# Rescheduling of the start and tail of the fused quantised-matmul and routed-LoRA kernel: split first load, first-row-tile scale on VectorE, reordered middle, and a third residual buffer for the last tile

A Trainium2 kernel in raw Bass, reviewed for correctness before it was run.

## The reference

~~~python
import numpy as np
import jax
import jax.numpy as jnp
def _softmax(x, axis=-1):
    return jax.nn.softmax(x, axis=axis)
def _gelu(x):
    return jax.nn.gelu(x, approximate=True)
def _silu(x):
    return jax.nn.silu(x)
def _sigmoid(x):
    return jax.nn.sigmoid(x)
def _layernorm(x, axis=-1, eps=1e-05):
    m = jnp.mean(x, axis=axis, keepdims=True)
    v = jnp.var(x, axis=axis, keepdims=True)
    return (x - m) / jnp.sqrt(v + eps)
def _scatter_add(tgt, idx, src, axis=0):
    return tgt.at[idx].add(src)
def _segment_sum(src, seg, n):
    return jax.ops.segment_sum(src, seg, n)
kernel_name = 'mk_xattn_ffn_d1_seqx_r4_7d979f'
def setup_inputs(seed: int=0):
    np.random.seed(seed)
    _w = jnp.asarray
    def _rec_inputs():
        import jax
        import jax.numpy as jnp
        _rk = jax.random.key(seed)
        x = -0.000125 + 0.9999 * jax.random.normal(jax.random.fold_in(_rk, 1), (2, 512, 1024), jnp.float32)
        _lenS = 512 - jax.random.randint(jax.random.fold_in(_rk, 7), (2,), 0, max(1, 512 // 4) + 1, jnp.int32)
        _lenS2 = 1024 - jax.random.randint(jax.random.fold_in(_rk, 8), (2,), 0, max(1, 1024 // 4) + 1, jnp.int32)
        _ctx_4096P = jax.random.normal(jax.random.fold_in(_rk, 11), (2, 16, 1024), jnp.float32)
        _ctx_4096c = jax.random.dirichlet(jax.random.fold_in(_rk, 511), 0.3 * jnp.ones((16,), jnp.float32), (2, 1024))
        _ctx_4096t = jnp.einsum('bsk,bkd->bsd', _ctx_4096c, _ctx_4096P)
        _ctx_4096t = _ctx_4096t * jax.lax.rsqrt(jnp.mean(jnp.square(_ctx_4096t)) + 1e-12) * 0.953939
        ctx_4096 = -5.72187e-05 + 0.999849 * (_ctx_4096t + 0.3 * jax.random.normal(jax.random.fold_in(_rk, 611), (2, 1024, 1024), jnp.float32))
        return (x, ctx_4096)
    x, ctx_4096 = _rec_inputs()
    def _L0_xattn_setup():
        import jax, jax.numpy as jnp
        import numpy as np
        QMIN = 0.0
        QMAX = 255.0
        def fake_quant(x, scale, zp):
            s = scale.reshape(())
            z = zp.reshape(())
            q = jnp.clip(jnp.round(x / s + z), QMIN, QMAX)
            return (q - z) * s
        key = jax.random.key(seed)
        k1, k2 = jax.random.split(key)
        B, M, K, N = (4, 512, 1024, 1024)
        x1 = jax.random.normal(k1, (B, M, K), dtype=jnp.float32)
        x2 = jax.random.normal(k2, (B, K, N), dtype=jnp.float32)
        x1_scale = jnp.full((1,), 8.0 / 255.0, dtype=jnp.float32)
        x1_zp = jnp.full((1,), 128.0, dtype=jnp.float32)
        x2_scale = jnp.full((1,), 8.0 / 255.0, dtype=jnp.float32)
        x2_zp = jnp.full((1,), 128.0, dtype=jnp.float32)
        return {'x1': x1, 'x2': x2, 'x1_scale': x1_scale, 'x1_zp': x1_zp, 'x2_scale': x2_scale, 'x2_zp': x2_zp}
    _L0_xattn_all = _L0_xattn_setup()
    _L0_xattn_in = {k: v for k, v in _L0_xattn_all.items() if k in ('x1_scale', 'x1_zp', 'x2_scale', 'x2_zp')}
    del _L0_xattn_all
    def _L0_ffn_setup():
        import jax, jax.numpy as jnp
        import numpy as np
        R = 16
        LORA_ALPHA = 16
        SCALING = LORA_ALPHA / R
        key = jax.random.key(seed)
        kx, kr, ka = jax.random.split(key, 3)
        B, S, D, DO, E = (4, 512, 1024, 1024, 8)
        x = jax.random.normal(kx, (B, S, D), dtype=jnp.float32)
        bound_r = 1.0 / np.sqrt(D)
        route_w = jax.random.uniform(kr, (E, D), jnp.float32, -bound_r, bound_r)
        bound_a = 1.0 / np.sqrt(D)
        A = jax.random.uniform(ka, (E, R, D), jnp.float32, -bound_a, bound_a)
        kb = jax.random.fold_in(key, 7)
        Bw = jax.random.normal(kb, (E, DO, R), dtype=jnp.float32) * 0.02
        return {'x': x, 'route_w': route_w, 'A': A, 'Bw': Bw}
    _L0_ffn_all = _L0_ffn_setup()
    _L0_ffn_in = {k: v for k, v in _L0_ffn_all.items() if k in ('route_w', 'A', 'Bw')}
    del _L0_ffn_all
    return {'x': x, 'ctx_4096': ctx_4096, 'L0_xattn_x1_scale': _L0_xattn_in['x1_scale'], 'L0_xattn_x1_zp': _L0_xattn_in['x1_zp'], 'L0_xattn_x2_scale': _L0_xattn_in['x2_scale'], 'L0_xattn_x2_zp': _L0_xattn_in['x2_zp'], 'L0_ffn_route_w': _L0_ffn_in['route_w'], 'L0_ffn_A': _L0_ffn_in['A'], 'L0_ffn_Bw': _L0_ffn_in['Bw']}
def reference(x, ctx_4096, L0_xattn_x1_scale, L0_xattn_x1_zp, L0_xattn_x2_scale, L0_xattn_x2_zp, L0_ffn_route_w, L0_ffn_A, L0_ffn_Bw):
    import jax
    import jax.numpy as jnp
    def _L0_xattn_ref(x1, x2, x1_scale, x1_zp, x2_scale, x2_zp):
        import jax, jax.numpy as jnp
        import numpy as np
        QMIN = 0.0
        QMAX = 255.0
        def fake_quant(x, scale, zp):
            s = scale.reshape(())
            z = zp.reshape(())
            q = jnp.clip(jnp.round(x / s + z), QMIN, QMAX)
            return (q - z) * s
        q1 = fake_quant(x1, x1_scale, x1_zp)
        q2 = fake_quant(x2, x2_scale, x2_zp)
        return jnp.matmul(q1, q2)
    def _L0_ffn_ref(x, route_w, A, Bw):
        import jax, jax.numpy as jnp
        import numpy as np
        R = 16
        LORA_ALPHA = 16
        SCALING = LORA_ALPHA / R
        logits = jnp.einsum('bsd,ed->bse', x, route_w)
        topk_v, topk_idx = jax.lax.top_k(logits, 1)
        E = logits.shape[-1]
        route_weight = jax.nn.one_hot(topk_idx[..., 0], E, dtype=logits.dtype) * topk_v
        h = jnp.einsum('bsd,erd->bser', x, A)
        wh = route_weight[..., None] * h
        out = jnp.einsum('bser,eor->bso', wh, Bw) * SCALING
        return out
    x = x + _L0_xattn_ref(_layernorm(x, axis=-1), ctx_4096, L0_xattn_x1_scale, L0_xattn_x1_zp, L0_xattn_x2_scale, L0_xattn_x2_zp)
    x = x + _L0_ffn_ref(_layernorm(x, axis=-1), L0_ffn_route_w, L0_ffn_A, L0_ffn_Bw)
    return x
_drawn_inputs = setup_inputs
def setup_inputs(seed=0):
    import zlib
    import numpy as np
    out = dict(_drawn_inputs(seed))
    spreads = {}
    factors = {'L0_ffn_route_w': 8.0, 'L0_ffn_A': 8.0, 'L0_ffn_Bw': 8.0}
    for name, (base, spread) in spreads.items():
        noise = np.random.default_rng([zlib.crc32(name.encode()), seed]).standard_normal(out[name].shape)
        drawn = base * np.exp(spread * noise) if base else spread * noise
        out[name] = jnp.asarray(drawn.astype(out[name].dtype))
    for name, factor in factors.items():
        out[name] = (out[name] * factor).astype(out[name].dtype)
    return out
~~~

## The kernel before

This version passed the check below.

~~~python
from contextlib import ExitStack
import concourse.bass as bass
from concourse import mybir
ALU = mybir.AluOpType
ACT = mybir.ActivationFunctionType
F32 = mybir.dt.float32
BF16 = mybir.dt.bfloat16
I16 = mybir.dt.int16
F32R = mybir.dt.float32r
U8 = mybir.dt.uint8
U32 = mybir.dt.uint32
I32 = mybir.dt.int32
P = 128
EPS = 1e-5
QMAX = 255.0
def build(nc, x, ctx_in, given_in, w_in, b_in, out):
    B, S, D = x.shape
    N = ctx_in.shape[2]
    ER = b_in.shape[0]
    T = B * S // P
    K = D // P
    H = 512
    W = w_in.shape[1] // K
    E = W - ER
    R = ER // E
    assert ER == P and N == 2 * H and D == N and T == 8 and K == 8 and B == 2 and E == 8
    x_dram = x.rearrange("b s d -> (b s) d").rearrange("(t p) d -> t p d", p=P)
    out_dram = out.rearrange("b s d -> (b s) d").rearrange("(t p) d -> t p d", p=P)
    ctx_dram = ctx_in.rearrange("b (j c p) n -> b j p c n", p=P, c=2)
    with ExitStack() as stack:
        def sb(name, shape, dt):
            return stack.enter_context(nc.sbuf_tensor(name, shape, dt))
        def bank(name, shape, dt):
            return stack.enter_context(nc.psum_tensor(name, shape, dt))
        def sem(name):
            return stack.enter_context(nc.semaphore(name))
        x_all = sb("x_all", [P, T, D], F32)
        ctx_f = sb("ctx_f", [P, B, K, N], F32)
        ctx_r = sb("ctx_r", [P, 2, N], I16)
        ctx_rp = sb("ctx_rp", [P, 4, N], I16)
        q2 = sb("q2", [P, B * K, N], BF16)
        q1_u8 = sb("q1_u8", [P, 2, D], U8)
        a1 = sb("a1", [P, 2, D], BF16)
        a1T = sb("a1T", [P, 2, K, P], BF16)
        x2 = sb("x2", [P, 3, N], F32)
        x2T = sb("x2T", [P, 2, K, P], F32)
        squares = sb("squares", [P, N], BF16)
        wT = sb("wT", [P, K, W], F32)
        bT = sb("bT", [P, N], F32)
        b_hi = sb("b_hi", [P, N], F32R)
        b_lo = sb("b_lo", [P, N], F32R)
        w_fold = sb("w_fold", [P, 7, W], F32)
        w_sum = sb("w_sum", [P, W], F32)
        lh = sb("lh", [P, 2, W], F32)
        wh = sb("wh", [P, ER], F32)
        whT_hi = sb("whT_hi", [P, P], F32R)
        whT_lo = sb("whT_lo", [P, P], F32R)
        ident = sb("ident", [P, P], F32)
        ident_b = sb("ident_b", [P, P], BF16)
        ones = sb("ones", [P, P], F32)
        expert = sb("expert", [P, ER], F32)
        stats = sb("stats", [P, 12], F32)
        mean_var = sb("mean_var", [P, 2], F32)
        ln1 = sb("ln1", [P, 8, T], F32)
        scale1 = sb("scale1", [P, T], F32)
        shift1 = sb("shift1", [P, T], F32)
        a1_sum = sb("a1_sum", [P, T], F32)
        ln2 = sb("ln2", [P, 8, T], F32)
        top8 = sb("top8", [P, 8], F32)
        top_at = sb("top_at", [P, 8], U32)
        given = sb("given", [P, 4], F32)
        zi_u8 = sb("zi_u8", [P, 1], U8)
        fixed = sb("fixed", [P, 9], F32)
        rest = sb("rest", [P, 3, P], BF16)
        rest_f = sb("rest_f", [P, 2, P], F32)
        flag = sb("flag", [P, 1], I32)
        g_s1, g_z1, g_s2, g_z2 = (given[:, i:i + 1] for i in range(4))
        r_s1, r_s2, zi1, neg_zi1, f1, k_f1, s12, neg_s12z2, neg_s12 = (fixed[:, i:i + 1] for i in range(9))
        MEAN, VAR, INV, ROOT, E1, E2, E3, NSCALE = range(8)
        SUM0, SUM1, NMEAN, SQSUM, VAR2, INV2, COEF, U = range(8)
        p_t1 = bank("p_t1", [P, K * P], BF16)
        p_main = bank("p_main", [P, 2, H], F32)
        p_t2 = bank("p_t2", [P, 2, H], F32)
        p_s2 = bank("p_s2", [P, H], F32)
        p_s3 = bank("p_s3", [P, 2, H], F32)
        p_whT = p_s2[:, 256:256 + P]
        given_landed = sem("given_landed")
        x_in = [sem(f"x_in{i}") for i in range(2)]
        ctx_sem = [sem(f"ctx_in{j}") for j in range(K // 2)]
        w_landed, b_landed = sem("w_landed"), sem("b_landed")
        const_set, const_ready = sem("const_set"), sem("const_ready")
        fixed_ready, rest_ready = sem("fixed_ready"), sem("rest_ready")
        dve_step, pool_step = sem("dve_step"), sem("pool_step")
        inv1_ready, root_ready, ln1_ready = sem("inv1_ready"), sem("root_ready"), sem("ln1_ready")
        q1_ready, a1_ready, t1_done, a1T_ready = sem("q1_ready"), sem("a1_ready"), sem("t1_done"), sem("a1T_ready")
        pool_rounded, q2_ready = sem("pool_rounded"), sem("q2_ready")
        pool_clipped = sem("pool_clipped")
        main_done, x2_ready, t2_done, x2T_ready = sem("main_done"), sem("x2_ready"), sem("t2_done"), sem("x2T_ready")
        mean2_ready, sq_ready = sem("mean2_ready"), sem("sq_ready")
        s2_done, wh_ready, t3_done = sem("s2_done"), sem("wh_ready"), sem("t3_done")
        whT_hi_ready, whT_ready = sem("whT_hi_ready"), sem("whT_ready")
        s3_done, res_ready = sem("s3_done"), sem("res_ready")
        out_stored = [sem(f"out_stored{i}") for i in range(2)]
        last_stored = [sem(f"last_stored{i}") for i in range(4)]
        w_folded = sem("w_folded")
        w_sum_done, w_sum_ready, b_hi_ready, b_lo_ready = sem("w_sum_done"), sem("w_sum_ready"), sem("b_hi_ready"), sem("b_lo_ready")
        block = stack.enter_context(nc.Block())
        POOL_ROUNDS = ((0, 3), (0, 5)) + tuple((1, k) for k in range(K))
        READ_AT = (4, 6) + tuple(K + k + 1 for k in range(K))
        @block.sync
        def _(sp):
            def load_x(t):
                if t >= 2:
                    sp.wait_ge(x_in[t % 2], 16 * (t // 2))
                sp.dma_start(x_all[:, t, :], x_dram[t]).then_inc(x_in[t % 2], 16)
            def load_ctx(b, j):
                if b:
                    sp.wait_ge(ctx_sem[j], 16)
                sp.dma_start(ctx_f[:, b, 2 * j:2 * j + 2, :], ctx_dram[b, j]).then_inc(ctx_sem[j], 16)
            load_x(0)
            load_x(1)
            for j in range(3):
                load_ctx(0, j)
            load_x(2)
            load_ctx(0, 3)
            sp.dma_start(wT[:, :, :], w_in.rearrange("p (k w) -> p k w", w=W)).then_inc(w_landed, 16)
            load_x(3)
            sp.dma_start(bT[:, :], b_in).then_inc(b_landed, 16)
            load_x(4)
            for j in range(3):
                load_ctx(1, j)
            load_x(5)
            load_ctx(1, 3)
            load_x(6)
            load_x(7)
            with sp.Fori(0, T // 2 - 1) as i:
                for j in range(2):
                    sp.wait_ge(res_ready, 4 * i + 2 * j + 2)
                    sp.dma_start(out_dram[bass.ds(2 * i + j, 1)].rearrange("a p d -> p a d"), x_all[:, bass.ds(2 * i + j, 1), :]).then_inc(out_stored[j], 16)
            for t in range(T - 2, T):
                for h in range(2):
                    sp.wait_ge(res_ready, 2 * t + h + 1)
                    sp.dma_start(out_dram[t][:, H * h:H * h + H], x_all[:, t, H * h:H * h + H]).then_inc(last_stored[2 * (t % 2) + h], 16)
            for h in range(2):
                sp.wait_ge(out_stored[h], 16 * (T // 2 - 1))
            for stored in last_stored:
                sp.wait_ge(stored, 16)
        @block.gpsimd
        def _(pool):
            steps = [0]
            def link(ins):
                steps[0] += 1
                ins.then_inc(pool_step, 1)
                pool.wait_ge(pool_step, steps[0])
            nc.gpsimd.memset(ident_b[:, :], 0.0).then_inc(const_set, 1)
            nc.gpsimd.memset(ident[:, :], 0.0).then_inc(const_set, 1)
            for n, m in enumerate((ident_b, ident)):
                pool.wait_ge(const_set, n + 1)
                nc.gpsimd.affine_select(out=m[:, :], in_=m[:, :], compare_op=ALU.not_equal, fill=1.0, base=0,
                                        pattern=[[-1, P]], channel_multiplier=1).then_inc(const_ready, 1)
            nc.gpsimd.memset(ones[:, :], 1.0).then_inc(const_ready, 1)
            nc.gpsimd.iota(expert[:, :], [[1, E], [0, R]], base=0, channel_multiplier=0,
                           allow_small_or_imprecise_dtypes=True).then_inc(const_ready, 1)
            def ln1_finish(t):
                def col(i):
                    return ln1[:, i, t:t + 1]
                pool.wait_ge(root_ready, t + 1)
                link(nc.gpsimd.tensor_tensor(col(E1), col(ROOT), col(ROOT), ALU.mult))
                link(nc.gpsimd.tensor_tensor(col(E2), col(E1), col(VAR), ALU.mult))
                link(nc.gpsimd.tensor_scalar(col(E3), col(E2), 0.5, -1.5, ALU.mult, ALU.add))
                link(nc.gpsimd.tensor_scalar(col(NSCALE), col(E3), col(ROOT), r_s1, ALU.mult, ALU.mult))
                nc.gpsimd.tensor_scalar(scale1[:, t:t + 1], col(NSCALE), -1.0, 1.0, ALU.mult, ALU.mult)
                nc.gpsimd.tensor_scalar(shift1[:, t:t + 1], col(NSCALE), col(MEAN), g_z1,
                                        ALU.mult, ALU.add).then_inc(ln1_ready, 1)
            def round_ctx(n):
                b, k = POOL_ROUNDS[n]
                pool.wait_ge(ctx_sem[k // 2], 16 * (b + 1))
                if n >= 4:
                    pool.wait_ge(q2_ready, READ_AT[n - 4])
                nc.gpsimd.tensor_scalar(ctx_rp[:, n % 4, :], ctx_f[:, b, k, :], r_s2, g_z2, ALU.mult, ALU.add).then_inc(pool_rounded, 1)
            pool.wait_ge(fixed_ready, 1)
            ln1_finish(0)
            ln1_finish(1)
            round_ctx(0)
            round_ctx(1)
            ln1_finish(2)
            pool.wait_ge(w_landed, 16)
            link(nc.gpsimd.tensor_tensor(w_fold[:, 0:4, :], wT[:, 0:4, :], wT[:, 4:8, :], ALU.add))
            link(nc.gpsimd.tensor_tensor(w_fold[:, 4:6, :], w_fold[:, 0:2, :], w_fold[:, 2:4, :], ALU.add))
            nc.gpsimd.tensor_tensor(w_fold[:, 6, :], w_fold[:, 4, :], w_fold[:, 5, :], ALU.add).then_inc(w_folded, 1)
            ln1_finish(3)
            for n in range(2, 2 + K):
                round_ctx(n)
                if n == 3:
                    ln1_finish(4)
            ln1_finish(5)
            ln1_finish(6)
            ln1_finish(7)
        @block.scalar
        def _(act):
            def ln1_root(t):
                act.wait_ge(inv1_ready, t + 1)
                nc.scalar.activation(ln1[:, ROOT, bass.ds(t, 1)], ln1[:, INV, bass.ds(t, 1)], ACT.Sqrt).then_inc(root_ready, 1)
            def quantise(t):
                quantise_u8(t)
                centre(t)
            def quantise_u8(t):
                p = t % 2
                act.wait_ge(ln1_ready, t + 1)
                nc.scalar.activation(q1_u8[:, bass.ds(p, 1), :], x_all[:, bass.ds(t, 1), :], ACT.Identity,
                                     scale=scale1[:, bass.ds(t, 1)], bias=shift1[:, bass.ds(t, 1)]).then_inc(q1_ready, 1)
            def centre(t):
                p = t % 2
                act.wait_ge(q1_ready, t + 1)
                nc.scalar.activation(a1[:, bass.ds(p, 1), :], q1_u8[:, bass.ds(p, 1), :], ACT.Identity, bias=neg_zi1,
                                     accum_out=a1_sum[:, bass.ds(t, 1)]).then_inc(a1_ready, 1)
            def copy_a1T(t):
                act.wait_ge(t1_done, t + 1)
                nc.scalar.copy(a1T[:, bass.ds(t % 2, 1), :, :].rearrange("p a k m -> p (a k m)"), p_t1[:, :]).then_inc(a1T_ready, 1)
            def copy_x2T(t, h):
                act.wait_ge(t2_done, 2 * t + h + 1)
                nc.scalar.copy(x2T[:, bass.ds(t % 2, 1), 4 * h:4 * h + 4, :].rearrange("p a k m -> p (a k m)"), p_t2[:, h, :]).then_inc(x2T_ready, 1)
            def square(t, buffer=None):
                act.wait_ge(mean2_ready, t + 1)
                nc.scalar.activation(squares[:, :], x2[:, bass.ds(t if buffer is None else buffer, 1), :].rearrange("p a n -> p (a n)"), ACT.Square,
                                     bias=ln2[:, NMEAN, bass.ds(t, 1)], accum_out=ln2[:, SQSUM, bass.ds(t, 1)]).then_inc(sq_ready, 1)
            def copy_whT(t):
                act.wait_ge(t3_done, t + 1)
                nc.scalar.copy(whT_hi[:, :], p_whT).then_inc(whT_hi_ready, 1)
            act.dma_start(given[:, :], given_in.rearrange("(a b) -> a b", a=1).broadcast_to([P, 4])).then_inc(given_landed, 16)
            ln1_root(0)
            act.wait_ge(fixed_ready, 1)
            ln1_root(1)
            quantise(0)
            quantise_u8(1)
            copy_a1T(0)
            centre(1)
            copy_a1T(1)
            ln1_root(2)
            quantise(2)
            ln1_root(3)
            act.wait_ge(main_done, 2)
            copy_a1T(2)
            copy_x2T(0, 0)
            copy_x2T(0, 1)
            square(0)
            act.wait_ge(b_landed, 16)
            nc.scalar.copy(b_hi[:, :], bT[:, :]).then_inc(b_hi_ready, 1)
            quantise(3)
            ln1_root(4)
            copy_x2T(1, 0)
            copy_x2T(1, 1)
            copy_whT(0)
            act.wait_ge(main_done, 4)
            copy_a1T(3)
            square(1)
            quantise(4)
            def period(t, buffer):
                act.wait_ge(s3_done, 2 * t - 4)
                copy_x2T(t - 1, 0)
                copy_whT(t - 2)
                copy_x2T(t - 1, 1)
                square(t - 1, buffer)
                ln1_root(t + 2)
                act.wait_ge(main_done, 2 * t)
                copy_a1T(t + 1)
                quantise(t + 2)
            with act.Fori(3, 6) as t:
                period(t, 1 + t % 2)
            for t in range(6, T + 1):
                act.wait_ge(s3_done, 2 * t - 4)
                copy_x2T(t - 1, 0)
                if t < 8:
                    copy_whT(t - 2)
                copy_x2T(t - 1, 1)
                if t == 8:
                    copy_whT(6)
                square(t - 1, 1 + t % 2)
                if t == 6:
                    act.wait_ge(main_done, 2 * t)
                    copy_a1T(t + 1)
            act.wait_ge(s3_done, 14)
            copy_whT(7)
        @block.vector
        def _(dve):
            class Steps:
                n = 0
                loop = 0
            def link(ins):
                Steps.n += 1
                ins.then_inc(dve_step, 1)
                dve.wait_ge(dve_step, Steps.loop + Steps.n)
            def mark(ins):
                Steps.n += 1
                ins.then_inc(dve_step, 1)
            def seen():
                dve.wait_ge(dve_step, Steps.loop + Steps.n)
            tt, ts, stt = nc.vector.tensor_tensor, nc.vector.tensor_scalar, nc.vector.scalar_tensor_tensor
            dve.wait_ge(given_landed, 16)
            nc.vector.reciprocal(r_s1, g_s1)
            nc.vector.tensor_copy(zi_u8[:, :], g_z1)
            link(tt(s12, g_s1, g_s2, ALU.mult))
            nc.vector.reciprocal(r_s2, g_s2)
            nc.vector.tensor_copy(zi1, zi_u8[:, :])
            link(ts(neg_zi1, zi_u8[:, :], -1.0, None, ALU.mult))
            tt(f1, g_z1, zi1, ALU.subtract)
            stt(out=neg_s12z2, in0=s12, scalar=-1.0, in1=g_z2, op0=ALU.mult, op1=ALU.mult).then_inc(fixed_ready, 1)
            def half_stats(t, h):
                return nc.vector.bn_stats(stats[:, 6 * h:6 * h + 6], x_all[:, bass.ds(t, 1), H * h:H * h + H].rearrange("p a d -> p (a d)"))
            def mean_and_var(t):
                link(nc.vector.bn_aggr(mean_var[:, :], stats[:, :]))
                ts(ln1[:, MEAN, bass.ds(t, 1)], mean_var[:, 0:1], 1.0, None, ALU.mult)
                link(ts(ln1[:, VAR, bass.ds(t, 1)], mean_var[:, 1:2], EPS, None, ALU.add))
                nc.vector.reciprocal(ln1[:, INV, bass.ds(t, 1)], ln1[:, VAR, bass.ds(t, 1)]).then_inc(inv1_ready, 1)
            def ln1_stats(t):
                dve.wait_ge(x_in[t % 2], 16 * (t // 2 + 1))
                half_stats(t, 0)
                link(half_stats(t, 1))
                mean_and_var(t)
            def round_clip(b, k, r, done):
                link(ts(ctx_r[:, r, :], ctx_f[:, b, k, :], r_s2, g_z2, ALU.mult, ALU.add))
                ts(q2[:, b * K + k, :], ctx_r[:, r, :], QMAX, 0.0, ALU.min, ALU.max).then_inc(done, 1)
            def finish_clip(n):
                b, k = POOL_ROUNDS[n]
                dve.wait_ge(pool_rounded, n + 1)
                ts(q2[:, b * K + k, :], ctx_rp[:, n % 4, :], QMAX, 0.0, ALU.min, ALU.max).then_inc(q2_ready, 1)
            ln1_stats(0)
            ln1_stats(1)
            dve.wait_ge(ctx_sem[0], 16)
            round_clip(0, 0, 0, q2_ready)
            round_clip(0, 1, 1, q2_ready)
            dve.wait_ge(const_ready, 4)
            ts(k_f1, f1, float(D), None, ALU.mult)
            ts(flag[:, :], f1, 0.0, None, ALU.not_equal)
            link(ts(rest_f[:, 0, :], ones[:, :], f1, -1.0, ALU.mult, ALU.mult))
            link(nc.vector.tensor_copy(rest[:, 0, :], rest_f[:, 0, :]))
            link(tt(rest_f[:, 1, :], rest_f[:, 0, :], rest[:, 0, :], ALU.subtract))
            link(nc.vector.tensor_copy(rest[:, 1, :], rest_f[:, 1, :]))
            link(tt(rest_f[:, 0, :], rest_f[:, 1, :], rest[:, 1, :], ALU.subtract))
            nc.vector.tensor_copy(rest[:, 2, :], rest_f[:, 0, :]).then_inc(rest_ready, 1)
            dve.wait_ge(ctx_sem[1], 16)
            dve.wait_ge(q2_ready, 2)
            round_clip(0, 2, 0, q2_ready)
            finish_clip(0)
            dve.wait_ge(ctx_sem[2], 16)
            round_clip(0, 4, 1, q2_ready)
            finish_clip(1)
            ln1_stats(2)
            dve.wait_ge(ctx_sem[3], 16)
            dve.wait_ge(q2_ready, 3)
            round_clip(0, 6, 0, q2_ready)
            dve.wait_ge(q2_ready, 5)
            round_clip(0, 7, 1, q2_ready)
            ln1_stats(3)
            def col(i, t):
                return ln2[:, i, bass.ds(t, 1)]
            def half(buffer, h):
                return x2[:, bass.ds(buffer, 1), H * h:H * h + H].rearrange("p a d -> p (a d)")
            def join_main(t, h, buffer, product=p_main):
                dve.wait_ge(main_done, 2 * t + h + 1)
                stt(out=half(buffer, h), in0=product[:, h, :], scalar=s12,
                    in1=x_all[:, bass.ds(t, 1), H * h:H * h + H].rearrange("p a d -> p (a d)"), op0=ALU.mult, op1=ALU.add,
                    accum_out=col(SUM0 + h, t)).then_inc(x2_ready, 1)
            def mean2(t):
                dve.wait_ge(x2_ready, 2 * t + 2)
                ts(col(NMEAN, t), col(SUM0, t), col(SUM1, t), -1.0 / N, ALU.add, ALU.mult).then_inc(mean2_ready, 1)
            def offset(t):
                ts(col(U, t), a1_sum[:, bass.ds(t, 1)], k_f1, neg_s12z2, ALU.subtract, ALU.mult)
            def pick(t, p_s2=p_s2):
                dve.wait_ge(sq_ready, t + 1)
                link(ts(col(VAR2, t), col(SQSUM, t), 1.0 / N, EPS, ALU.mult, ALU.add))
                dve.wait_ge(s2_done, t + 1)
                dve.wait_ge(mean2_ready, t + 1)
                link(stt(out=lh[:, 0, :], in0=w_sum[:, :], scalar=col(NMEAN, t), in1=p_s2[:, 0:W], op0=ALU.mult, op1=ALU.add))
                mark(nc.vector.reciprocal(col(INV2, t), col(VAR2, t)))
                link(nc.vector.max(top8[:, :], lh[:, 0, 0:E]))
                mark(ts(col(COEF, t), top8[:, 0:1], col(INV2, t), None, ALU.mult))
                link(nc.vector.max_index(top_at[:, :], top8[:, :], lh[:, 0, 0:E]))
                mark(stt(out=lh[:, 1, E:W], in0=expert[:, :], scalar=top_at[:, 0:1], in1=lh[:, 0, E:W], op0=ALU.is_equal, op1=ALU.mult))
            def weigh(t):
                seen()
                ts(wh[:, :], lh[:, 1, E:W], col(COEF, t), None, ALU.mult).then_inc(wh_ready, 1)
            def split_whT(t):
                dve.wait_ge(whT_hi_ready, t + 1)
                tt(whT_lo[:, :], p_whT, whT_hi[:, :].bitcast(F32), ALU.subtract).then_inc(whT_ready, 1)
            def finish(t, buffer, halves=(0, 1), product=p_s3):
                for h in halves:
                    dve.wait_ge(s3_done, 2 * t + h + 1)
                    stt(out=x_all[:, bass.ds(t, 1), H * h:H * h + H].rearrange("p a d -> p (a d)"), in0=product[:, h, :], scalar=col(U, t),
                        in1=half(buffer, h), op0=ALU.add, op1=ALU.add).then_inc(res_ready, 1)
            join_main(0, 0, 0)
            join_main(0, 1, 0)
            mean2(0)
            offset(0)
            dve.wait_ge(w_sum_done, 1)
            nc.vector.tensor_copy(w_sum[:, :], p_s2[:, 0:W]).then_inc(w_sum_ready, 1)
            join_main(1, 0, 1, p_s3)
            join_main(1, 1, 1, p_s3)
            mean2(1)
            offset(1)
            ln1_stats(4)
            dve.wait_ge(b_hi_ready, 1)
            tt(b_lo[:, :], bT[:, :], b_hi[:, :].bitcast(F32), ALU.subtract).then_inc(b_lo_ready, 1)
            join_main(2, 0, 2)
            dve.wait_ge(w_sum_ready, 1)
            pick(0)
            weigh(0)
            finish_clip(2)
            finish_clip(3)
            split_whT(0)
            join_main(2, 1, 2)
            mean2(2)
            finish_clip(4)
            finish_clip(5)
            pick(1)
            weigh(1)
            finish_clip(6)
            finish_clip(7)
            finish(0, 0)
            def period(t, p, finished, more=True):
                if more:
                    half_stats(t + 2, 0)
                split_whT(t - 2)
                if more:
                    link(half_stats(t + 2, 1))
                offset(t - 1)
                if more:
                    mean_and_var(t + 2)
                finish(t - 2, finished)
                if isinstance(t, int) and t == 3:
                    finish_clip(8)
                    finish_clip(9)
                dve.wait_ge(res_ready, 2 * t - 2)
                join_main(t, 0, p)
                pick(t - 1)
                join_main(t, 1, p)
                weigh(t - 1)
                mean2(t)
            dve.wait_ge(x_in[0], 16 * (T // 2))
            dve.wait_ge(x_in[1], 16 * (T // 2))
            period(3, 1, 1)
            LINKS = 10
            before = Steps.n
            for t in range(4, 6):
                pass
                period(t, 2 - t % 2, 2 - t % 2)
            pass
            pass
            period(6, 2, 2, more=False)
            split_whT(5)
            offset(6)
            finish(5, 1)
            dve.wait_ge(res_ready, 12)
            join_main(7, 0, 1)
            join_main(7, 1, 1)
            mean2(7)
            offset(7)
            pick(6)
            weigh(6)
            split_whT(6)
            pick(7, p_main[:, 0, :])
            weigh(7)
            finish(6, 2, (0,))
            split_whT(7)
            finish(6, 2, (1,))
            finish(7, 1, product=p_main)
        @block.tensor
        def _(pe):
            def transpose_a1(t, p):
                pe.wait_ge(a1_ready, t + 1)
                pe.wait_ge(a1T_ready, t)
                for k in range(K):
                    last = nc.tensor.transpose(p_t1[:, P * k:P * k + P], a1[:, p, P * k:P * k + P], ident_b[:, :])
                last.then_inc(t1_done, 1)
            def product(out, b, p, h, k):
                return nc.tensor.matmul(out[:, h, :], a1T[:, p, k, :], q2[:, bass.ds(b * K + k, 1), H * h:H * h + H].rearrange("p a n -> p (a n)"),
                                        start=(k == 0), stop=(k == K - 1))
            def add_rest(out, b, h):
                with nc.tensor.If(has_rest != 0):
                    for k in range(K):
                        for part in range(3):
                            nc.tensor.matmul(out[:, h, :], rest[:, part, :], q2[:, bass.ds(b * K + k, 1), H * h:H * h + H].rearrange("p a n -> p (a n)"),
                                             start=False, stop=False)
            def main(b, p, h, k0, k1):
                for k in range(k0, k1):
                    if k == K - 1:
                        add_rest(p_main, b, h)
                    last = product(p_main, b, p, h, k)
                if k1 == K:
                    last.then_inc(main_done, 1)
            def transpose_x2(t, p):
                pe.wait_ge(x2_ready, 2 * t + 2)
                for h in range(2):
                    for k in range(4 * h, 4 * h + 4):
                        last = nc.tensor.transpose(p_t2[:, h, P * (k % 4):P * (k % 4) + P], x2[:, p, P * k:P * k + P], ident[:, :])
                    last.then_inc(t2_done, 1)
            def logits_and_h(t, p, p_s2=p_s2, ks=range(K)):
                for k in ks:
                    if k % 4 == 0:
                        pe.wait_ge(x2T_ready, 2 * t + k // 4 + 1)
                    last = nc.tensor.matmul(p_s2[:, 0:W], x2T[:, p, k, :], wT[:, k, :], start=(k == 0), stop=(k == K - 1))
                if k == K - 1:
                    last.then_inc(s2_done, 1)
            def transpose_wh(t):
                pe.wait_ge(wh_ready, t + 1)
                nc.tensor.transpose(p_whT, wh[:, :], ident[:, :]).then_inc(t3_done, 1)
            def lora_out(t, out=p_s3):
                pe.wait_ge(whT_ready, t + 1)
                for h in range(2):
                    n = slice(H * h, H * h + H)
                    nc.tensor.matmul(out[:, h, :], whT_hi[:, :], b_hi[:, n], start=True, stop=False)
                    nc.tensor.matmul(out[:, h, :], whT_hi[:, :], b_lo[:, n], start=False, stop=False)
                    nc.tensor.matmul(out[:, h, :], whT_lo[:, :], b_hi[:, n], start=False, stop=True).then_inc(s3_done, 1)
            pe.wait_ge(const_ready, 4)
            transpose_a1(0, 0)
            pe.wait_ge(a1T_ready, 1)
            for k in range(4):
                pe.wait_ge(q2_ready, k + 1)
                for h in range(2):
                    product(p_main, 0, 0, h, k)
                if k == 2:
                    transpose_a1(1, 1)
            pe.wait_ge(a1T_ready, 2)
            for k in range(4):
                for h in range(2):
                    product(p_s3, 0, 1, h, k)
            pe.wait_ge(rest_ready, 1)
            has_rest = pe.value_load(flag[0:1, 0:1], min_val=0, max_val=1)
            for k in range(4, K):
                pe.wait_ge(q2_ready, k + 1)
                for p, out in enumerate((p_main, p_s3)):
                    for h in range(2):
                        if k == K - 1:
                            add_rest(out, 0, h)
                        last = product(out, 0, p, h, k)
                        if k == K - 1:
                            last.then_inc(main_done, 1)
            transpose_a1(2, 0)
            pe.wait_ge(w_folded, 1)
            nc.tensor.matmul(p_s2[:, 0:W], ones[:, :], w_fold[:, 6, :], start=True, stop=True).then_inc(w_sum_done, 1)
            transpose_x2(0, 0)
            pe.wait_ge(a1T_ready, 3)
            main(0, 0, 0, 0, K)
            pe.wait_ge(w_sum_ready, 1)
            logits_and_h(0, 0)
            pe.wait_ge(x2T_ready, 2)
            transpose_x2(1, 1)
            main(0, 0, 1, 0, 4)
            transpose_a1(3, 1)
            transpose_wh(0)
            main(0, 0, 1, 4, K)
            pe.wait_ge(whT_ready, 1)
            logits_and_h(1, 1)
            pe.wait_ge(b_lo_ready, 1)
            lora_out(0)
            def period(t, p, b, x2_buffer, more=True):
                pe.wait_ge(a1T_ready, t + 1)
                pe.wait_ge(x2_ready, 2 * t - 1)
                main(b, p, 0, 0, K)
                pe.wait_ge(x2T_ready, 2 * t - 2)
                transpose_x2(t - 1, x2_buffer)
                transpose_wh(t - 2)
                main(b, p, 1, 0, 4)
                pe.wait_ge(res_ready, 2 * t - 4)
                lora_out(t - 2)
                if more:
                    transpose_a1(t + 1, 1 - p)
                    logits_and_h(t - 1, 1 - p)
                main(b, p, 1, 4, K)
                if not more:
                    logits_and_h(t - 1, 1 - p)
            with pe.Fori(0, 2) as i:
                period(2 * i + 3, 1, i, 2)
                pe.wait_ge(q2_ready, 2 * K)
                period(2 * i + 4, 0, 1, 1)
            period(7, 1, 1, 2, more=False)
            pe.wait_ge(x2T_ready, 14)
            transpose_x2(7, 1)
            logits_and_h(7, 1, p_main[:, 0, :], range(4))
            transpose_wh(6)
            logits_and_h(7, 1, p_main[:, 0, :], range(4, K))
            pe.wait_ge(res_ready, 12)
            lora_out(6)
            transpose_wh(7)
            lora_out(7, p_main)
def kernel(**inputs):
    import numpy as _np
    import concourse.bacc as _bacc
    from concourse import mybir as _mybir
    from concourse.bass_utils import run_bass_kernel_spmd as _run
    a = {k: _np.asarray(v) for k, v in inputs.items()}
    experts, rank, d = a["L0_ffn_A"].shape
    k = d // 128
    w = _np.concatenate([a["L0_ffn_route_w"].T, a["L0_ffn_A"].reshape(experts * rank, d).T], axis=1)
    arrays = {
        "x": a["x"],
        "ctx": a["ctx_4096"],
        "given": _np.concatenate([a["L0_xattn_x1_scale"], a["L0_xattn_x1_zp"], a["L0_xattn_x2_scale"], a["L0_xattn_x2_zp"]]),
        "down": w.reshape(k, 128, w.shape[1]).transpose(1, 0, 2).reshape(128, k * w.shape[1]),
        "up": a["L0_ffn_Bw"].transpose(0, 2, 1).reshape(experts * rank, -1),
    }
    arrays = {f"in_{n}_dram": _np.ascontiguousarray(v) for n, v in arrays.items()}
    nc = _bacc.Bacc("TRN2", target_bir_lowering=False, num_devices=1)
    args = [nc.dram_tensor(n, v.shape, _mybir.dt.from_np(v.dtype), kind="ExternalInput").ap() for n, v in arrays.items()]
    args.append(nc.dram_tensor("out_0_dram", (2, 512, 1024), _mybir.dt.from_np(_np.dtype("float32")), kind="ExternalOutput").ap())
    build(nc, *args)
    return _run(nc, [arrays], core_ids=[0]).results[0]["out_0_dram"]
~~~

## The change

The change shortens the critical path at both ends of the kernel. The first row tile is loaded in two halves so its statistics start earlier, and its Newton step moves from GpSimd to VectorE. In the middle, tile 3's statistics move later and the first routing decision moves earlier. At the end, tile 7 uses the free `x2` buffer 0, its two halves are transposed separately, and tile 6's logits run between those transposes.

~~~diff
--- before.py
+++ after.py
@@ -84,8 +84,9 @@
         p_s2 = bank("p_s2", [P, H], F32)
         p_s3 = bank("p_s3", [P, 2, H], F32)
         p_whT = p_s2[:, 256:256 + P]
         given_landed = sem("given_landed")
+        x0_half = sem("x0_half")
         x_in = [sem(f"x_in{i}") for i in range(2)]
         ctx_sem = [sem(f"ctx_in{j}") for j in range(K // 2)]
         w_landed, b_landed = sem("w_landed"), sem("b_landed")
         const_set, const_ready = sem("const_set"), sem("const_ready")
@@ -116,9 +117,10 @@
             def load_ctx(b, j):
                 if b:
                     sp.wait_ge(ctx_sem[j], 16)
                 sp.dma_start(ctx_f[:, b, 2 * j:2 * j + 2, :], ctx_dram[b, j]).then_inc(ctx_sem[j], 16)
-            load_x(0)
+            sp.dma_start(x_all[:, 0, 0:H], x_dram[0][:, 0:H]).then_inc(x0_half, 16)
+            sp.dma_start(x_all[:, 0, H:D], x_dram[0][:, H:D]).then_inc(x_in[0], 16)
             load_x(1)
             for j in range(3):
                 load_ctx(0, j)
             load_x(2)
@@ -178,9 +180,9 @@
                 if n >= 4:
                     pool.wait_ge(q2_ready, READ_AT[n - 4])
                 nc.gpsimd.tensor_scalar(ctx_rp[:, n % 4, :], ctx_f[:, b, k, :], r_s2, g_z2, ALU.mult, ALU.add).then_inc(pool_rounded, 1)
             pool.wait_ge(fixed_ready, 1)
-            ln1_finish(0)
+            pool.wait_ge(ln1_ready, 1)
             ln1_finish(1)
             round_ctx(0)
             round_ctx(1)
             ln1_finish(2)
@@ -266,36 +268,38 @@
                 copy_a1T(t + 1)
                 quantise(t + 2)
             with act.Fori(3, 6) as t:
                 period(t, 1 + t % 2)
-            for t in range(6, T + 1):
+            for t in (6, 7):
                 act.wait_ge(s3_done, 2 * t - 4)
                 copy_x2T(t - 1, 0)
-                if t < 8:
-                    copy_whT(t - 2)
+                copy_whT(t - 2)
                 copy_x2T(t - 1, 1)
-                if t == 8:
-                    copy_whT(6)
                 square(t - 1, 1 + t % 2)
                 if t == 6:
-                    act.wait_ge(main_done, 2 * t)
-                    copy_a1T(t + 1)
+                    act.wait_ge(main_done, 12)
+                    copy_a1T(7)
+            copy_x2T(7, 0)
+            act.wait_ge(sq_ready, 7)
+            square(7, 0)
+            copy_x2T(7, 1)
+            act.wait_ge(s3_done, 12)
+            copy_whT(6)
             act.wait_ge(s3_done, 14)
             copy_whT(7)
         @block.vector
         def _(dve):
             class Steps:
                 n = 0
-                loop = 0
             def link(ins):
                 Steps.n += 1
                 ins.then_inc(dve_step, 1)
-                dve.wait_ge(dve_step, Steps.loop + Steps.n)
+                dve.wait_ge(dve_step, Steps.n)
             def mark(ins):
                 Steps.n += 1
                 ins.then_inc(dve_step, 1)
             def seen():
-                dve.wait_ge(dve_step, Steps.loop + Steps.n)
+                dve.wait_ge(dve_step, Steps.n)
             tt, ts, stt = nc.vector.tensor_tensor, nc.vector.tensor_scalar, nc.vector.scalar_tensor_tensor
             dve.wait_ge(given_landed, 16)
             nc.vector.reciprocal(r_s1, g_s1)
             nc.vector.tensor_copy(zi_u8[:, :], g_z1)
@@ -316,16 +320,31 @@
                 dve.wait_ge(x_in[t % 2], 16 * (t // 2 + 1))
                 half_stats(t, 0)
                 link(half_stats(t, 1))
                 mean_and_var(t)
+            def newton_0():
+                def c(i):
+                    return ln1[:, i, 0:1]
+                dve.wait_ge(root_ready, 1)
+                link(tt(c(E1), c(ROOT), c(ROOT), ALU.mult))
+                link(tt(c(E2), c(E1), c(VAR), ALU.mult))
+                link(ts(c(E3), c(E2), -0.5, 1.5, ALU.mult, ALU.add))
+                link(ts(scale1[:, 0:1], c(E3), c(ROOT), r_s1, ALU.mult, ALU.mult))
+                link(ts(c(NSCALE), scale1[:, 0:1], -1.0, None, ALU.mult))
+                ts(shift1[:, 0:1], c(NSCALE), c(MEAN), g_z1, ALU.mult, ALU.add).then_inc(ln1_ready, 1)
             def round_clip(b, k, r, done):
                 link(ts(ctx_r[:, r, :], ctx_f[:, b, k, :], r_s2, g_z2, ALU.mult, ALU.add))
                 ts(q2[:, b * K + k, :], ctx_r[:, r, :], QMAX, 0.0, ALU.min, ALU.max).then_inc(done, 1)
             def finish_clip(n):
                 b, k = POOL_ROUNDS[n]
                 dve.wait_ge(pool_rounded, n + 1)
                 ts(q2[:, b * K + k, :], ctx_rp[:, n % 4, :], QMAX, 0.0, ALU.min, ALU.max).then_inc(q2_ready, 1)
-            ln1_stats(0)
+            dve.wait_ge(x0_half, 16)
+            half_stats(0, 0)
+            dve.wait_ge(x_in[0], 16)
+            link(half_stats(0, 1))
+            mean_and_var(0)
+            newton_0()
             ln1_stats(1)
             dve.wait_ge(ctx_sem[0], 16)
             round_clip(0, 0, 0, q2_ready)
             round_clip(0, 1, 1, q2_ready)
@@ -350,9 +369,8 @@
             dve.wait_ge(q2_ready, 3)
             round_clip(0, 6, 0, q2_ready)
             dve.wait_ge(q2_ready, 5)
             round_clip(0, 7, 1, q2_ready)
-            ln1_stats(3)
             def col(i, t):
                 return ln2[:, i, bass.ds(t, 1)]
             def half(buffer, h):
                 return x2[:, bass.ds(buffer, 1), H * h:H * h + H].rearrange("p a d -> p (a d)")
@@ -391,26 +409,27 @@
             join_main(0, 0, 0)
             join_main(0, 1, 0)
             mean2(0)
             offset(0)
+            ln1_stats(3)
             dve.wait_ge(w_sum_done, 1)
             nc.vector.tensor_copy(w_sum[:, :], p_s2[:, 0:W]).then_inc(w_sum_ready, 1)
             join_main(1, 0, 1, p_s3)
             join_main(1, 1, 1, p_s3)
             mean2(1)
             offset(1)
             ln1_stats(4)
-            dve.wait_ge(b_hi_ready, 1)
-            tt(b_lo[:, :], bT[:, :], b_hi[:, :].bitcast(F32), ALU.subtract).then_inc(b_lo_ready, 1)
-            join_main(2, 0, 2)
             dve.wait_ge(w_sum_ready, 1)
             pick(0)
             weigh(0)
+            join_main(2, 0, 2)
+            split_whT(0)
+            dve.wait_ge(b_hi_ready, 1)
+            tt(b_lo[:, :], bT[:, :], b_hi[:, :].bitcast(F32), ALU.subtract).then_inc(b_lo_ready, 1)
+            join_main(2, 1, 2)
+            mean2(2)
             finish_clip(2)
             finish_clip(3)
-            split_whT(0)
-            join_main(2, 1, 2)
-            mean2(2)
             finish_clip(4)
             finish_clip(5)
             pick(1)
             weigh(1)
@@ -426,34 +445,29 @@
                 offset(t - 1)
                 if more:
                     mean_and_var(t + 2)
                 finish(t - 2, finished)
-                if isinstance(t, int) and t == 3:
+                if t == 3:
                     finish_clip(8)
                     finish_clip(9)
                 dve.wait_ge(res_ready, 2 * t - 2)
                 join_main(t, 0, p)
                 pick(t - 1)
                 join_main(t, 1, p)
                 weigh(t - 1)
                 mean2(t)
-            dve.wait_ge(x_in[0], 16 * (T // 2))
-            dve.wait_ge(x_in[1], 16 * (T // 2))
+            dve.wait_ge(x_in[1], 48)
             period(3, 1, 1)
-            LINKS = 10
-            before = Steps.n
-            for t in range(4, 6):
-                pass
-                period(t, 2 - t % 2, 2 - t % 2)
-            pass
-            pass
+            dve.wait_ge(x_in[0], 64)
+            dve.wait_ge(x_in[1], 64)
+            period(4, 2, 2)
+            period(5, 1, 1)
             period(6, 2, 2, more=False)
             split_whT(5)
             offset(6)
+            join_main(7, 0, 0)
             finish(5, 1)
-            dve.wait_ge(res_ready, 12)
-            join_main(7, 0, 1)
-            join_main(7, 1, 1)
+            join_main(7, 1, 0)
             mean2(7)
             offset(7)
             pick(6)
             weigh(6)
@@ -462,9 +476,9 @@
             weigh(7)
             finish(6, 2, (0,))
             split_whT(7)
             finish(6, 2, (1,))
-            finish(7, 1, product=p_main)
+            finish(7, 0, product=p_main)
         @block.tensor
         def _(pe):
             def transpose_a1(t, p):
                 pe.wait_ge(a1_ready, t + 1)
@@ -487,11 +501,11 @@
                         add_rest(p_main, b, h)
                     last = product(p_main, b, p, h, k)
                 if k1 == K:
                     last.then_inc(main_done, 1)
-            def transpose_x2(t, p):
-                pe.wait_ge(x2_ready, 2 * t + 2)
-                for h in range(2):
+            def transpose_x2(t, p, halves=(0, 1)):
+                for h in halves:
+                    pe.wait_ge(x2_ready, 2 * t + h + 1)
                     for k in range(4 * h, 4 * h + 4):
                         last = nc.tensor.transpose(p_t2[:, h, P * (k % 4):P * (k % 4) + P], x2[:, p, P * k:P * k + P], ident[:, :])
                     last.then_inc(t2_done, 1)
             def logits_and_h(t, p, p_s2=p_s2, ks=range(K)):
@@ -517,9 +531,9 @@
             for k in range(4):
                 pe.wait_ge(q2_ready, k + 1)
                 for h in range(2):
                     product(p_main, 0, 0, h, k)
-                if k == 2:
+                if k == 1:
                     transpose_a1(1, 1)
             pe.wait_ge(a1T_ready, 2)
             for k in range(4):
                 for h in range(2):
@@ -566,17 +580,17 @@
                 if more:
                     transpose_a1(t + 1, 1 - p)
                     logits_and_h(t - 1, 1 - p)
                 main(b, p, 1, 4, K)
-                if not more:
-                    logits_and_h(t - 1, 1 - p)
             with pe.Fori(0, 2) as i:
                 period(2 * i + 3, 1, i, 2)
                 pe.wait_ge(q2_ready, 2 * K)
                 period(2 * i + 4, 0, 1, 1)
             period(7, 1, 1, 2, more=False)
             pe.wait_ge(x2T_ready, 14)
-            transpose_x2(7, 1)
+            transpose_x2(7, 0, (0,))
+            logits_and_h(6, 0)
+            transpose_x2(7, 0, (1,))
             logits_and_h(7, 1, p_main[:, 0, :], range(4))
             transpose_wh(6)
             logits_and_h(7, 1, p_main[:, 0, :], range(4, K))
             pe.wait_ge(res_ready, 12)
~~~

## The check

The check is the build for the chip, then a run in the instruction-level simulator with its race detector on. The run must end, and the outputs must be finite and agree with the reference within bounds. The ways it can end:

A. it passes
B. a data race: two accesses to the same memory (SBUF, PSUM or DRAM) that nothing orders, a PSUM bank conflict among them
C. a semaphore race: a wait that different increments can meet, or an increment or clear that is not ordered with a wait and can change what the wait sees
D. deadlock or hang: instructions wait on each other for ever, whether the build finds the cycle, the simulator stops, or the run times out
E. NaN or inf turns up in an output or on the way
F. wrong values: finite, but they differ from the reference by more than the check allows
G. a read of memory that was never written or still holds another tile's data, or an access out of bounds
H. the build refuses the kernel: no space, an operand or instruction that the hardware rules do not allow, or a check of the builder such as low-precision accumulation
I. the chip stops the program with an error

## The review, before the run

**Split load of tile 0.** Columns 0:H signal `x0_half` and the rest signal `x_in[0]`. VectorE waits for both before `half_stats(0, 1)`. ScalarE reads the tile only after `ln1_ready` 1, which VectorE raises after both waits. `x_in[0]` still gets 16 for each of tiles 0, 2, 4 and 6, so 64 is right, and `load_x(2)` waits for 16 first. `dve.wait_ge(x_in[1], 48)` covers tiles 1, 3 and 5, and `load_x(7)` cannot start before 48. The waits for 64 stand before `period(4, 2, 2)`, the first reader of tile 6.

**`newton_0`.** Every dependent step is linked. MEAN and VAR are covered by the link on VAR, and `r_s1` by earlier links. The sign moves from E3 to NSCALE, so the fp32 values are unchanged. `ln1_ready` now has two incrementing engines. GpSimd waits `ln1_ready` 1 before `ln1_finish(1)`, so the increments are ordered and ScalarE's wait for 1 can be met only by VectorE. ScalarE's `ln1_root(0)` needs only `inv1_ready` 1, so there is no cycle.

**Middle of VectorE.** `ln1_stats(3)` now follows `join_main(0, 1, 0)`, which needs `main_done` 2. That needs a1T of tiles 0 and 1, both made before ScalarE blocks in `ln1_root(3)`. `split_whT(0)` needs `transpose_wh(0)`. TensorE reaches it after `transpose_x2(1, 1)` and `transpose_a1(3, 1)`, whose inputs VectorE has already enabled. `join_main(2, 0, 2)` needs `main_done` 5, issued earlier on TensorE.

The clips keep their order, so `q2_ready` 9 to 16 still match `READ_AT`. `round_ctx(6)` needs 9 and `finish_clip(2)` gives it before `finish_clip(6)` waits. `offset(0)` and `offset(1)` are each followed by links before `finish` reads U.

**TensorE.** `transpose_x2` waits for 2t+1 and then 2t+2. The second half of `p_main` is overwritten only after the second wait, and `p_main[:, 0]` after `x2_ready` 2t-1. Moving `transpose_a1(1, 1)` to k == 1 touches only `p_t1`, guarded by `a1T_ready` 1.

**The tail, which deserves the least trust.** `x2[:, 0]` was last read by `transpose_x2(0, 0)`, `square(0)` and `finish(0, 0)`. All are ordered before tile 7, the last by the `res_ready` waits of the periods. That is why the `res_ready` 12 wait can go. `square(7, 0)`, `transpose_x2(7, 0, ...)` and `finish(7, 0, product=p_main)` all name buffer 0.

The values on TensorE run as follows:
- `x2T_ready` 14 comes first, then `x2_ready` 15 and a transpose to `p_t2[:, 0]`, giving `t2_done` 15.
- `logits_and_h(6, 0)` gives `s2_done` 7. The `p_s2` bank is free because `wh_ready` 6 and `whT_ready` 6 were awaited in `period(7)`.
- `x2_ready` 16 then gives `t2_done` 16.
- Logits 7 wait for `x2T_ready` 15 and 16 and use `p_main[:, 0]`. `transpose_wh(6)` between their two parts uses another bank, so the accumulation bits survive.

ScalarE does `copy_x2T(7, 0)`, then `square(7, 0)` on `mean2_ready` 8, then `copy_x2T(7, 1)`. VectorE reaches `mean2(7)` after `finish(5, 1)`, whose `s3_done` 12 comes from `lora_out(5)` in `period(7)`. VectorE then needs `s2_done` 7, which needs nothing from ScalarE past `x2T_ready` 14. No cycle exists.

Moving `square(7)` ahead of `copy_whT(6)` removes the old indirect order between two writes of `squares`. `act.wait_ge(sq_ready, 7)` restores it. `s3_done` 12 stands before `copy_whT(6)` and 14 before `copy_whT(7)`, which protects `whT_hi`. The overwrite of `x2T[:, 1]` is safe because `t2_done` 15 follows logits 5 in TensorE order.

**Other checks.** Halves of `p_t2` and `p_main` are separate 2 KiB banks. `mean2(7)` orders `offset(6)`. `res_ready` still counts tiles in order for the stores. No reference to `Steps.loop` remains, and VectorE is fully unrolled so `dve_step` counts hold.

Chances: A 87%, B 4%, C 2%, D 3%, E 0.5%, F 1.5%, G 0.5%, H 1%, I 0.5%.

Forecast: A

## The result

The version passed the check.

## An earlier try

An earlier version of this change failed with a data race:

~~~text
RaceCondition: Single-core race (core 0)
WRITE(squares) without proper synchronization with prior op WRITE(squares) which is Activation instruction #61, but this WRITE is only synchronized with Activation instructions through #60.
Prior Instruction I-464 : ACT Activation wait:S[mean2_ready]>=7 out=[dt.bfloat16@squares_set:[[1024, 128], [1, 1024]], dt.float32@ln2_set+30:[[64, 128], [1, 1]]] in=[dt.float32@x2_set+2048:[[3072, 128], [1, 1024]], dt.float32@ln2_set+22:[[64, 128], [1, 1]], 1, 0] func=ActivationFunctionType.Square  update:S[sq_ready]++1
Current Instruction I-468 : ACT Activation wait:S[mean2_ready]>=8 out=[dt.bfloat16@squares_set:[[1024, 128], [1, 1024]], dt.float32@ln2_set+31:[[64, 128], [1, 1]]] in=[dt.float32@x2_set:[[3072, 128], [1, 1024]], dt.float32@ln2_set+23:[[64, 128], [1, 1]], 1, 0] func=ActivationFunctionType.Square  update:S[sq_ready]++1
~~~

From that version to this one:

~~~diff
--- before.py
+++ after.py
@@ -279,6 +279,7 @@
                     act.wait_ge(main_done, 12)
                     copy_a1T(7)
             copy_x2T(7, 0)
+            act.wait_ge(sq_ready, 7)
             square(7, 0)
             copy_x2T(7, 1)
             act.wait_ge(s3_done, 12)
~~~

## Which parts matter

Each of these was run through the same check:

- the change without its part at lines 270 to 297 (from `for t in range(6, T + 1):`) of the kernel before: gave wrong values ("output 0 (2, 512, 1024): relative error 1.104e-01 (under 2e-2 is asked for); farthest at (1, 410, 236): -158.21649169921875 for -16.21855926513672")
- the change without its part at lines 439 to 466 (from `dve.wait_ge(x_in[0], 16 * (T // 2))`) of the kernel before: gave wrong values ("output 0 (2, 512, 1024): relative error 3.139e-01 (under 2e-2 is asked for); farthest at (1, 497, 309): -70.97102355957031 for 131.16519165039062")

## Why

The riskiest place is the end of the kernel, where tile 7 moves from `x2` buffer 1 to buffer 0 and three engines must agree on it. VectorE writes it with `join_main(7, 0, 0)` and `join_main(7, 1, 0)` and reads it in `finish(7, 0, product=p_main)`. TensorE reads it in `transpose_x2(7, 0, (0,))` and `(1,)`, and ScalarE reads it in `square(7, 0)`.

Two runs show that this agreement matters.
- **Old ScalarE tail.** At t = 8, `square(t - 1, 1 + t % 2)` reads buffer 1, which `period(5, 1, 1)` filled with tile 5. Tile 7's variance then comes from tile 5's rows. The run gave relative error 1.104e-01, farthest at (1, 410, 236). Rows 384 to 511 of batch 1 are tile 7.
- **Old VectorE part.** Tile 7 goes to buffer 1, while TensorE and ScalarE read buffer 0, which still holds tile 0. The run gave 3.139e-01, farthest at (1, 497, 309), again in tile 7.

Both runs ended in wrong values, with no race reported. Stale but ordered data is not a race.

Buffer 0 is free by then:
- `square(0)` is seen through `sq_ready` 1 in `pick(0)`.
- The transposes of tile 0 are seen through `s2_done` 1.
- `finish(0, 0)` is seen through `dve.wait_ge(res_ready, 2 * t - 2)`, which is 4 in `period(3, 1, 1)`.

The old `dve.wait_ge(res_ready, 12)` guarded buffer 1 against `finish(5, 1)`, so it is no longer needed there. TensorE keeps its own `res_ready` 12 before `lora_out(6)`.

The second place is the scratch `squares`. In the old tail, `copy_whT(6)` stood before the last square and waited for `t3_done` 7. That follows `wh_ready` 7, and VectorE raises it after `pick(6)` has waited for `sq_ready` 7. So ScalarE knew indirectly that `square(6, 2)` was complete.

The new tail puts `square(7, 0)` first. Its `mean2_ready` 8 comes from `mean2(7)`, which stands before `pick(6)` and proves nothing about `sq_ready` 7. The earlier try without `act.wait_ge(sq_ready, 7)` failed with "WRITE(squares) without proper synchronization with prior op WRITE(squares)". That line is the only difference between the two versions, so it decides the race. The new wait closes no cycle, because only ScalarE's own earlier `square(6, 2)` must finish.

The interleaved transposes and logits hold by reading:
- `x2T_ready` 14 frees both halves of `p_t2`, and `x2_ready` 15 and 16 precede the two transposes.
- `logits_and_h(6, 0)` reuses `p_s2` after `wh_ready` 6 and `whT_ready` 6.
- `logits_and_h(7, 1, p_main[:, 0, :], range(4))` comes after `x2_ready` 15, so `join_main(7, 0, 0)` has read that bank.
- `act.wait_ge(s3_done, 12)` still stands before `copy_whT(6)`, so `lora_out(5)` has finished with `whT_hi`.

At the front, the arithmetic of `newton_0` on VectorE differs from that of `ln1_finish(0)` on GpSimd in where the sign is applied, so by reading `scale1` and `shift1` keep their values. GpSimd raises `ln1_ready` for tile 1 after `pool.wait_ge(ln1_ready, 1)`. The path `inv1_ready` 2 to `root_ready` 2 appears to give the same order already. Removing that wait was not run.

The change was not run without the split load, `newton_0`, the reordered middle or the separate transposes. They rest on the pass and on reading.

## On a chip

The Trainium skill's PSUM page says that two engines touching one bank and quadrant at once raise an error on the chip. By the code's waits the reused `p_main` and `p_s2` banks are handed over in order, but no chip run is shown. Whether the chip rounds the float-to-`I16` and float-to-`U8` conversions as the simulator does rests on nothing shown.

## The review in hindsight

The forecast was right. The step that decided it was: "Moving `square(7)` ahead of `copy_whT(6)` removes the old indirect order between two writes of `squares`. `act.wait_ge(sq_ready, 7)` restores it." The earlier try without that wait failed on exactly this pair of writes.

Naming the tail as the place of least trust was right, and so was checking that `square(7, 0)`, `transpose_x2(7, 0, ...)` and `finish(7, 0, product=p_main)` all name buffer 0. Both runs with a part left out broke that agreement.

One real gap: the review asserted the old indirect order without tracing it. The chain runs from `t3_done` 7 back through `wh_ready` 7 to the `sq_ready` 7 wait in `pick(6)`. Writing it out would also have shown why `mean2_ready` 8 cannot replace it.

## What to carry to other kernels

When an instruction moves ahead of another on the same engine, list what the passed instruction's waits had proved, directly or through other engines, and find a wait that still proves it. The earlier try shows that the race detector demanded this here even for two writes of one scratch on one in-order engine, ScalarE. When a tile changes buffer, check the index in every writer and reader on every engine, because both partial versions here gave wrong values and no race report.
